# A change to a kernel

A Trainium2 kernel in raw Bass. Each change is traced through the code before it is run; then its result is given, and at the end why.

## The kernel

This version passes the check below. Parts that the changes do not touch are left out, as marked.

~~~python
from contextlib import ExitStack
import concourse.bass as bass
from concourse import mybir
F32, F16, I32, U32 = mybir.dt.float32, mybir.dt.float16, mybir.dt.int32, mybir.dt.uint32
ACT = mybir.ActivationFunctionType
ALU = mybir.AluOpType
AX_X = mybir.AxisListType.X
BIG = 1e30
BANK = 512
SLOT = 2 * BANK
SLOTS = 4
def item_plan(T, HEADS, FH, FC):
    plan = [(("edges",), "D"), (("bounds",), "D")]
    plan += [(("x0T", t), "AD"[t % 2]) for t in range(T)]
    plan += [(("xl1", t), "A") for t in range(T)]
    plan += [(("res1", t), "D") for t in range(T)]
    plan += [(("count", t), "D") for t in range(T)]
    for layer, heads in ((1, HEADS), (2, 1)):
        if layer == 2:
            plan += [(("h1T", t), "AD"[t % 2]) for t in range(T)]
            plan += [(("xl2", t), "A") for t in range(T)]
            plan += [(("res2", t), "D") for t in range(T)]
# ... lines 23 to 48 left out
def gnn_moe_kernel(nc, x, src, dst, g_W1, g_as1, g_ad1, g_b1, g_g1, g_be1, g_Wr1, g_br1, g_W2, g_as2, g_ad2,
                   g_b2, g_g2, g_be2, g_Wr2, g_br2, ln1_g, ln1_b, ln2_g, ln2_b, Wq, Wk, Wv, Wp, bp, Wg,
                   W1, b1, W2, b2, out):
    N, D = x.shape
    NE = src.shape[0]
    P = 125
    T = N // P
    HEADS, HID = g_as1.shape
    HC = HEADS * HID
    FH, _, HS = Wq.shape
    E, _, DF = W1.shape
    KD, KH = D // 128, HC // 128
    FC = FH * HS // 128
    G, J = 40, NE // (40 * P)
    assert T * P == N and G * J * P == NE and FC * 128 == FH * HS and HS == 64
    SCALE = float(D) ** -0.5
    EPS = 1e-5
    C, CW = 6, DF // 6
    CK = CW // 128
    assert CW == BANK and C % 2 == 0
    BR = 128
    NB = T + E - 1
# ... lines 71 to 74 left out
    for n, (_, who) in enumerate(plan):
        emptied.append((who, sum(w == who for _, w in plan[:n + 1])))
    hs_dram = nc.dram_tensor("sorted_tokens", [(NB + 1) * BR, D], F32, kind="Internal").ap()
    ys_dram = nc.dram_tensor("sorted_results", [(NB + 1) * BR, D], F32, kind="Internal").ap()
    with ExitStack() as ctx:
        def sem(name):
            return ctx.enter_context(nc.semaphore(name))
        SW = 6144
        area = ctx.enter_context(nc.sbuf_tensor("area", [128, 6 * SW], F32))
        TW, XW, CWD = KH * N, T * D, T * N
        low = ctx.enter_context(nc.sbuf_tensor("low", [128, TW + 2 * XW + CWD], F32))
        psum = ctx.enter_context(nc.psum_tensor("psum", [128, SLOTS * SLOT], F32))
        def A(slot, at, n, parts=128):
            return area[0:parts, slot * SW + at:slot * SW + at + n]
        def v3(ap, a):
            return ap.rearrange("p (a b) -> p a b", a=a)
        T_ = low[:, 0:TW]
        X_ = low[0:P, TW:TW + XW]
        S_ = low[0:P, TW + XW:TW + 2 * XW]
        C_ = low[0:P, TW + 2 * XW:TW + 2 * XW + CWD]
# ... lines 95 to 121 left out
        QT, KT = v3(A(5, 0, FC * N), FC), v3(A(3, 0, FC * N), FC)
# ... lines 123 to 131 left out
        w1_s = [v3(A(c, 0, KD * CW), KD) for c in range(C)]
        w2_s = [v3(A(c, KD * CW, CK * D), CK) for c in range(C)]
        xt = T_[:, 0:D]
        ht = v3(T_[:, D:D + KD * BR], KD)
        hid = [T_[:, 2 * D + i * CW:2 * D + (i + 1) * CW] for i in range(2)]
        hidT = [v3(T_[:, 2 * D + (2 + i) * CW:2 * D + (3 + i) * CW], CK) for i in range(2)]
        y_o = T_[:, 2 * D + 4 * CW:3 * D + 4 * CW]
        back = v3(C_[:, 0:3 * D], 3)
        back = [back[:, i, :] for i in range(3)] + [X_[:, 0:D], X_[:, D:2 * D]]
        smalls = ctx.enter_context(nc.sbuf_tensor("smalls", [128, 512], F32))
        carved = [0]
        def small(parts, *shape, dt=F32):
            n = 1
            for k in shape:
                n *= k
            v = smalls[0:parts, carved[0]:carved[0] + n]
            carved[0] += n
            assert carved[0] <= 512
            if dt is not F32:
                v = v.bitcast(dt)
            return v3(v, shape[0]) if len(shape) == 2 else v
        ident, ones = small(128, 128), small(128, 128)
# ... lines 154 to 157 left out
        cols = small(128, 4, KD)
        wg_s = small(128, KD, E)
        pos_i = small(P, T, dt=U32)
        tab = small(1, 3, E, dt=I32)
        nact, nblocks = small(1, 1, dt=I32), small(1, 1, dt=I32)
# ... lines 163 to 168 left out
        def scratch(parts, *shape):
            n = shape[0] * (shape[1] if len(shape) == 2 else 1)
            v = A(2, at2[0], n, parts)
            at2[0] += n
            assert at2[0] <= SW
            return v3(v, shape[0]) if len(shape) == 2 else v
        lg, sel, cum = scratch(P, T, E), scratch(P, T, E), scratch(P, T + 1, E)
        tmx, pos_f = scratch(P, T), scratch(P, T)
        iota8, desc8, zero8 = scratch(P, E), scratch(P, E), scratch(P, E)
        nblk, nblk_sum, start, active, active_sum, order, base8, junk8 = (scratch(P, E) for _ in range(8))
        match, prod, tab_f = scratch(1, E, E), scratch(1, E, E), scratch(1, 3, E)
        before = A(3, FC * N + N + D, P, P)
        selT = A(2, 0, N, E)
        b1T = T_[:, 4400:4400 + E * DF // 128]
# ... lines 183 to 199 left out
        y1_ok, routed, padded, scattered = sem("y1_ok"), sem("routed"), sem("padded"), sem("scattered")
        w1_in = [sem(f"w1_in{c}") for c in range(C)]
        w2_in = [sem(f"w2_in{c}") for c in range(C)]
        xt_in, xt_used, xtT, ht_ok = sem("xt_in"), sem("xt_used"), sem("xtT"), sem("ht_ok")
        hid_mm, hid_cp, hid_tr, hid_relu, hid_used = (sem(n) for n in ("hid_mm", "hid_cp", "hid_tr", "hid_relu", "hid_used"))
        y_cp, y_out = sem("y_cp"), sem("y_out")
        gathered = [sem(f"gathered{t}") for t in range(T)]
        final, stored, sel_ok = sem("final"), sem("stored"), sem("sel_ok")
        y_stored, all_stored = sem("y_stored"), sem("all_stored")
        def place(name, n=SLOT, parts=128):
            s = item[name] % SLOTS
            return psum[0:parts, s * SLOT:s * SLOT + n]
        def free(pe, name):
            if item[name] >= SLOTS:
                who, n = emptied[item[name] - SLOTS]
                pe.wait_ge(act_emptied if who == "A" else dve_emptied, n)
        def done(eng, name):
            eng.wait_ge(made, item[name] + 1)
        def was_emptied(eng, name):
            who, n = emptied[item[name]]
            eng.wait_ge(act_emptied if who == "A" else dve_emptied, n)
        def tview(name, k, n, parts=128):
            return v3(place(name, k * 128, parts), k)[:, :, 0:n]
        def bcast(row, parts):
            return bass.AP(tensor=row.tensor, offset=row.offset, ap=[[0, parts], [1, row.shape[0]]])
        def spread(ap, shape, keep):
            steps = [[0, shape[1]], [0, shape[2]]]
            steps[keep - 1] = [1, shape[keep]]
            return bass.AP(tensor=ap.tensor, offset=ap.offset, ap=[[ap.ap[0][0], shape[0]], *steps])
        block = ctx.enter_context(nc.Block())
        @block.sync
        def _(sp):
# ... lines 232 to 271 left out
            sp.dma_start(v3(b1_rows, 2), b1.rearrange("e f -> (e f)").rearrange("(a r c) -> r a c", a=2, c=128)).then_inc(late_in, 16)
            sp.wait_ge(routed, 1)
            n_active = sp.value_load(nact[0:1, 0:1], min_val=1, max_val=E)
            last_use = {0: ("OT", T - 1), 1: ("proj", T - 1), 2: ("b2sum", T - 1), 3: ("rank",), 4: ("gate",),
                        5: ("b2sum", T - 1)}
            with sp.Fori(0, n_active) as a:
                e = sp.value_load(tab[0:1, 0, bass.ds(a, 1)], min_val=0, max_val=E - 1)
                first = sp.value_load(tab[0:1, 2, bass.ds(a, 1)], min_val=0, max_val=NB - 1)
                for c in range(C):
                    done(sp, last_use[c])
                    if c == 5:
                        sp.wait_ge(scattered, 16 * T)
                    sp.wait_ge(hid_mm, first * C + (c + 1))
                    sp.dma_start(w1_s[c], W1[bass.ds(e, 1), :, c * CW:(c + 1) * CW]
                                 .rearrange("a (k p) n -> p (a k) n", p=128)).then_inc(w1_in[c], 16)
                    sp.wait_ge(hid_used, first * C + (c + 1))
                    sp.dma_start(w2_s[c], W2[bass.ds(e, 1), c * CW:(c + 1) * CW, :]
                                 .rearrange("a (k p) n -> p (a k) n", p=128)).then_inc(w2_in[c], 16)
            for t in range(T):
                sp.wait_ge(final, t + 2)
                sp.dma_start(out[t * P:(t + 1) * P, :], total[:, t, :]).then_inc(stored, 16)
            sp.wait_ge(stored, 16 * T)
        @block.gpsimd
        def _(pool):
            n = [0]
            def link(ins):
                n[0] += 1
                ins.then_inc(pstep, 1)
                pool.wait_ge(pstep, n[0])
# ... lines 301 to 310 left out
            pool.iota(g_i[:, 1:2], pattern=[[1, 1]], base=G, channel_multiplier=-1,
                      allow_small_or_imprecise_dtypes=True).then_inc(consts, 1)
            zeros = zero16.bitcast(F32)
            zsrc = bass.AP(tensor=zeros.tensor, offset=zeros.offset, ap=[[zeros.ap[0][0], 128], [0, NB + 1], [1, 256]])
# ... lines 315 to 318 left out
            def inverse_root(k):
                pool.wait_ge(var_ok, k + 1)
                link(pool.tensor_scalar(rstd, mv[:, :, 1], EPS, None, ALU.add))
                pool.tensor_tensor(rstd, rstd, half, ALU.pow).then_inc(rstd_ok, 1)
# ... lines 323 to 347 left out
            link(pool.iota(iota8, pattern=[[1, E]], base=0, channel_multiplier=0, allow_small_or_imprecise_dtypes=True))
# ... lines 349 to 354 left out
            for t in range(T):
                pool.indirect_dma_start(hs_dram, bass.IndirectOffsetOnAxis(ap=pos_i[:, t:t + 1], axis=0),
                                        n2[:, t, :], None).then_inc(scattered, 16)
            pool.wait_ge(scattered, 16 * T)
            was_emptied(pool, ("b1T",))
            pool.sem_inc(y_stored, 1)
            pool.dma_start(xt, hs_dram[0:BR, :]).then_inc(xt_in, 16)
            blocks = pool.value_load(nblocks[0:1, 0:1], min_val=1, max_val=NB)
            with pool.Fori(0, blocks) as b:
                pool.wait_ge(xt_used, b + 1)
                pool.dma_start(xt, hs_dram[bass.ds(b * BR + BR, BR), :]).then_inc(xt_in, 16)
                pool.wait_ge(y_cp, b + 2)
                pool.dma_start(ys_dram[bass.ds(b * BR, BR), :], y_o).then_inc(y_out, 16)
                pool.wait_ge(y_out, b * 16 + 16)
                pool.sem_inc(y_stored, 1)
            pool.wait_ge(xt_in, blocks * 16 + 16)
            pool.sem_inc(all_stored, 1)
            pool.wait_ge(all_stored, 1)
            pool.wait_ge(final, 1)
            for t in range(T):
# ... lines 375 to 377 left out
        def _(act):
            last = [-1]
            def emptied_by(name, ins):
                assert plan[item[name]][1] == "A" and item[name] > last[0]
                last[0] = item[name]
                ins.then_inc(act_emptied, 1)
            def copy(name, dst, src):
                done(act, name)
                emptied_by(name, act.activation(dst, src, ACT.Copy))
# ... lines 387 to 449 left out
            for t in range(T):
                if plan[item["h2T", t]][1] == "A":
# ... lines 452 to 455 left out
                    emptied_by(("h2T", t), ins)
            act.wait_ge(routed, 1)
            n_active = act.value_load(nact[0:1, 0:1], min_val=1, max_val=E)
            act.sem_inc(hid_cp, 2)
            act.sem_inc(y_cp, 1)
            with act.Fori(0, n_active) as a:
                nb = act.value_load(tab[0:1, 1, bass.ds(a, 1)], min_val=1, max_val=T)
                first = act.value_load(tab[0:1, 2, bass.ds(a, 1)], min_val=0, max_val=NB - 1)
                with act.Fori(0, nb) as i:
                    b = first + i
                    for c in range(C):
                        act.wait_ge(hid_mm, b * C + (C + c + 1))
                        act.wait_ge(hid_tr, b * C + (c + 1))
                        act.activation(hid[c % 2], psum[:, (c % 2) * BANK:(c % 2 + 1) * BANK],
                                       ACT.Copy).then_inc(hid_cp, 1)
                    act.wait_ge(hid_used, b * C + 2 * C)
                    act.wait_ge(y_stored, b + 1)
                    act.activation(v3(y_o, 2), v3(psum[:, 4 * BANK:6 * BANK], 2)[:, :, 0:D // 2],
                                   ACT.Copy).then_inc(y_cp, 1)
        @block.vector
        def _(dve):
            n = [0]
            def link(ins):
                n[0] += 1
                ins.then_inc(step, 1)
                dve.wait_ge(step, n[0])
            last = [-1]
            def emptied_by(name, ins):
                assert plan[item[name]][1] == "D" and item[name] > last[0]
                last[0] = item[name]
                ins.then_inc(dve_emptied, 1)
            def variance(k, view, width):
                if k:
                    dve.wait_ge(rstd_ok, k)
                for t in range(T):
                    for q in range(2):
                        ins = dve.bn_stats(stats[:, t, 6 * q:6 * q + 6], view[:, t, q * width // 2:(q + 1) * width // 2])
                link(ins)
                for t in range(T):
                    ins = dve.bn_aggr(mv[:, t, :], stats[:, t, :])
                ins.then_inc(var_ok, 1)
                dve.wait_ge(rstd_ok, k + 1)
            def normal(out_, in_, t):
                return dve.tensor_scalar(out_, in_, mv[:, t, 0:1], rstd[:, t:t + 1], ALU.subtract, ALU.mult)
# ... lines 500 to 532 left out
            def attention_values(layer, t, heads, width, xl, rows):
                was_emptied(dve, (f"xl{layer}", t))
                for h in range(heads):
                    for q, (row, a) in enumerate(zip(rows, (a_src, a_dst))):
                        junk = TW + (2 * h + q) * width
                        ins = dve.tensor_tensor_reduce(low[0:P, junk:junk + width], xl[:, t, h * width:(h + 1) * width],
                                                       row[:, h * width:(h + 1) * width], 1.0, 0.0, ALU.mult,
                                                       ALU.add, a[:, t, h:h + 1])
                link(ins)
# ... lines 542 to 564 left out
            def source_diagonals(layer, h):
                if (layer, h) != (1, 0):
                    done(dve, ("src_row", *((layer, h - 1) if h else (1, HEADS - 1))))
                for t in range(T):
                    ins = dve.tensor_scalar(diag_src[:, t * P:(t + 1) * P], ident[0:P, 0:P], a_src[:, t, h:h + 1],
                                            None, ALU.mult)
                ins.then_inc(row_ok, 1)
# ... lines 572 to 638 left out
            def affine_T(name, t, dst, g):
                if plan[item[name, t]][1] == "D":
                    done(dve, (name, t))
                    for k in range(KD):
                        ins = dve.tensor_scalar(dst[:, k, t * P:(t + 1) * P], tview((name, t), KD, P)[:, k, :],
                                                cols[:, g, k:k + 1], cols[:, g + 1, k:k + 1], ALU.mult, ALU.add)
                    emptied_by((name, t), ins)
# ... lines 646 to 672 left out
                    emptied_by(("OT", t), dve.tensor_copy(aT6[:, :, t * P:(t + 1) * P], tview(("OT", t), KD, P)))
# ... lines 674 to 676 left out
                emptied_by(("proj", t), dve.tensor_tensor(tok[:, t, :], place(("proj", t), D, P), tok[:, t, :], ALU.add))
# ... lines 678 to 686 left out
            emptied_by(("gate",), dve.tensor_copy(lg, v3(place(("gate",), T * E, P), T)))
            was_emptied(dve, ("gate",))
            def by_token(ap):
                return bass.AP(tensor=ap.tensor, offset=ap.offset, ap=[ap.ap[0], [1, T], [0, E]])
# ... lines 691 to 696 left out
            emptied_by(("rank",), dve.tensor_copy(cum, v3(place(("rank",), (T + 1) * E, P), T + 1)))
# ... lines 698 to 714 left out
            link(dve.tensor_tensor(match, spread(order, (1, E, E), 2), spread(iota8, (1, E, E), 1), ALU.is_equal))
            link(dve.tensor_tensor(match, match, spread(active, (1, E, E), 2), ALU.mult))
            for q, what in enumerate((iota8, nblk, start)):
                link(dve.tensor_tensor(prod, match, spread(what, (1, E, E), 2), ALU.mult))
                link(dve.tensor_reduce(tab_f[:, q, :], prod, AX_X, ALU.add))
            link(dve.tensor_copy(tab, tab_f))
            link(dve.tensor_copy(nblocks, nblk_sum[0:1, E - 1:E]))
            dve.tensor_copy(nact, active_sum[0:1, E - 1:E]).then_inc(routed, 1)
# ... lines 723 to 726 left out
                emptied_by(("b2sum", t), dve.tensor_tensor(total[:, t, :], place(("b2sum", t), D, P), total[:, t, :], ALU.add))
# ... lines 728 to 731 left out
            n_active = dve.value_load(nact[0:1, 0:1], min_val=1, max_val=E)
            dve.sem_inc(hid_relu, 2)
            dve.sem_inc(ht_ok, 1)
            with dve.Fori(0, n_active) as a:
                e = dve.value_load(tab[0:1, 0, bass.ds(a, 1)], min_val=0, max_val=E - 1)
                nb = dve.value_load(tab[0:1, 1, bass.ds(a, 1)], min_val=1, max_val=T)
                first = dve.value_load(tab[0:1, 2, bass.ds(a, 1)], min_val=0, max_val=NB - 1)
                with dve.Fori(0, nb) as i:
                    b = first + i
                    dve.wait_ge(xt_used, b + 1)
                    dve.wait_ge(hid_mm, b * C + C)
                    for k in range(KD):
                        ins = dve.tensor_scalar(ht[:, k, :], psum[:, 6 * BANK + k * BR:6 * BANK + (k + 1) * BR],
                                                cols[:, 2, k:k + 1], cols[:, 3, k:k + 1], ALU.mult, ALU.add)
                    ins.then_inc(ht_ok, 1)
                    for c in range(C):
                        dve.wait_ge(hid_tr, b * C + (c + 3))
                        dve.wait_ge(hid_used, b * C + (C + c - 1))
                        for j in range(CK):
                            ins = dve.tensor_scalar(
                                hidT[c % 2][:, j, :], psum[:, (2 + c % 2) * BANK + j * BR:(2 + c % 2) * BANK + (j + 1) * BR],
                                b1T[:, bass.ds(e * (C * CK) + (c * CK + j), 1)], 0.0, ALU.add, ALU.max)
                        ins.then_inc(hid_relu, 1)
# ... lines 755 to 758 left out
        def _(pe):
            def turn(name, k, tile):
                free(pe, name)
                w = tile.shape[-1] // k
                parts = tile.shape[0]
                for q in range(k):
                    ins = pe.transpose(place(name)[0:w, q * 128:q * 128 + parts], tile[:, q * w:(q + 1) * w],
                                       ident[0:parts, 0:parts])
                ins.then_inc(made, 1)
            def product(name, k, left, right, width, parts):
                free(pe, name)
                at = 0
                while at < width:
                    w = min(BANK, width - at)
                    for q in range(k):
                        ins = pe.matmul(place(name)[0:parts, at:at + w], left(q), right(q)[:, at:at + w],
                                        start=(q == 0), stop=(q == k - 1))
                    at += w
                ins.then_inc(made, 1)
# ... lines 778 to 916 left out
            was_emptied(pe, ("b2sum", T - 1))
            pe.wait_ge(routed, 1)
            n_active = pe.value_load(nact[0:1, 0:1], min_val=1, max_val=E)
            pe.sem_inc(hid_tr, 2)
            pe.sem_inc(hid_mm, C)
            pe.sem_inc(hid_used, C)
            with pe.Fori(0, n_active) as a:
                nb = pe.value_load(tab[0:1, 1, bass.ds(a, 1)], min_val=1, max_val=T)
                first = pe.value_load(tab[0:1, 2, bass.ds(a, 1)], min_val=0, max_val=NB - 1)
                with pe.Fori(0, nb) as i:
                    b = first + i
                    pe.wait_ge(xt_in, b * 16 + 16)
                    pe.wait_ge(ht_ok, b + 1)
                    for k in range(KD):
                        ins = pe.transpose(psum[:, 6 * BANK + k * BR:6 * BANK + (k + 1) * BR],
                                           xt[:, k * 128:(k + 1) * 128], ident)
                    ins.then_inc(xt_used, 1)
                    pe.wait_ge(ht_ok, b + 2)
                    def first_product(c):
                        pe.wait_ge(w1_in[c], a * 16 + 16)
                        pe.wait_ge(hid_cp, b * C + (c + 1))
                        for k in range(KD):
                            ins = pe.matmul(psum[:, (c % 2) * BANK:(c % 2 + 1) * BANK], ht[:, k, :], w1_s[c][:, k, :],
                                            start=(k == 0), stop=(k == KD - 1))
                        ins.then_inc(hid_mm, 1)
                    first_product(0)
                    for c in range(C):
                        if c + 1 < C:
                            first_product(c + 1)
                        pe.wait_ge(hid_cp, b * C + (c + 3))
                        pe.wait_ge(hid_relu, b * C + (c + 1))
                        for j in range(CK):
                            ins = pe.transpose(psum[:, (2 + c % 2) * BANK + j * BR:(2 + c % 2) * BANK + (j + 1) * BR],
                                               hid[c % 2][:, j * 128:(j + 1) * 128], ident)
                        ins.then_inc(hid_tr, 1)
                        pe.wait_ge(w2_in[c], a * 16 + 16)
                        pe.wait_ge(hid_relu, b * C + (c + 3))
                        if c == 0:
                            pe.wait_ge(y_cp, b + 1)
                        for j in range(CK):
                            for q in range(2):
                                ins = pe.matmul(psum[:, (4 + q) * BANK:(4 + q) * BANK + D // 2], hidT[c % 2][:, j, :],
                                                w2_s[c][:, j, q * D // 2:(q + 1) * D // 2],
                                                start=(c == 0 and j == 0), stop=(c == C - 1 and j == CK - 1))
                        ins.then_inc(hid_used, 1)
_INS = ['x', 'src', 'dst', 'L0_gnn_W1', 'L0_gnn_a_src1', 'L0_gnn_a_dst1', 'L0_gnn_b1', 'L0_gnn_g1', 'L0_gnn_be1',
# ... lines 963 to 966 left out
_OUTS = [((625, 768), 'float32')]
def kernel(**inputs):
# ... lines 969 to 974 left out
    for name in _INS:
        a = _np.ascontiguousarray(inputs[name])
        arrays[f"in_{name}_dram"] = a
        args.append(nc.dram_tensor(f"in_{name}_dram", a.shape, _mybir.dt.from_np(a.dtype), kind="ExternalInput").ap())
    for i, (shape, dtype) in enumerate(_OUTS):
        dt = _mybir.dt.from_np(_np.dtype(dtype))
        args.append(nc.dram_tensor(f"out_{i}_dram", shape, dt, kind="ExternalOutput").ap())
# ... lines 982 to 986 left out
~~~

## The check

Each version is built for the chip and then run in the instruction-level simulator with its race detector on. The run must end, and the outputs must be finite and agree with the reference within bounds. A version can fail by a data race, a semaphore race, a deadlock, NaN or inf, wrong values, a read of memory that it has not written, or a refusal by the build. The simulator fills memory that was never written with NaN and refuses most reads of bytes that still belong to an earlier tile.

## Change 1, to the kernel above

~~~diff
--- before.py
+++ after.py
@@ -74,8 +74,8 @@
     emptied = []
     for n, (_, who) in enumerate(plan):
         emptied.append((who, sum(w == who for _, w in plan[:n + 1])))
-    hs_dram = nc.dram_tensor("sorted_tokens", [(NB + 1) * BR, D], F32, kind="Internal").ap()
-    ys_dram = nc.dram_tensor("sorted_results", [(NB + 1) * BR, D], F32, kind="Internal").ap()
+    hs_dram = nc.dram_tensor("sorted_tokens", [(NB + 2) * BR, D], F32, kind="Internal").ap()
+    ys_dram = nc.dram_tensor("sorted_results", [(NB + 2) * BR, D], F32, kind="Internal").ap()
     with ExitStack() as ctx:
         def sem(name):
             return ctx.enter_context(nc.semaphore(name))
@@ -129,16 +129,37 @@
         h2T = v3(A(4, 0, KD * N), KD)
         b2_s = A(2, 4096, D, E)
         b1_rows = A(2, 4096 + D, 2 * 128, 96)
-        w1_s = [v3(A(c, 0, KD * CW), KD) for c in range(C)]
-        w2_s = [v3(A(c, KD * CW, CK * D), CK) for c in range(C)]
+        W1W, W2W = KD * CW // 2, CK * D // 2
+        w1_s = [[v3(A(c, q * W1W, W1W).bitcast(F16), KD) for q in range(2)] for c in range(C)]
+        w2_s = [[v3(A(c, 2 * W1W + q * W2W, W2W).bitcast(F16), CK) for q in range(2)] for c in range(C)]
+        RING = 4
+        raw = [low[:, at:at + W1W] for at in (TW, TW + W1W, TW + 2 * XW, TW + 2 * XW + W1W)]
+        assert W1W == W2W and 2 * W1W + D <= XW and 2 * W1W <= CWD
+        y_o = low[:, TW + 2 * W1W:TW + 2 * W1W + D]
         xt = T_[:, 0:D]
-        ht = v3(T_[:, D:D + KD * BR], KD)
-        hid = [T_[:, 2 * D + i * CW:2 * D + (i + 1) * CW] for i in range(2)]
-        hidT = [v3(T_[:, 2 * D + (2 + i) * CW:2 * D + (3 + i) * CW], CK) for i in range(2)]
-        y_o = T_[:, 2 * D + 4 * CW:3 * D + 4 * CW]
-        back = v3(C_[:, 0:3 * D], 3)
-        back = [back[:, i, :] for i in range(3)] + [X_[:, 0:D], X_[:, D:2 * D]]
-        smalls = ctx.enter_context(nc.sbuf_tensor("smalls", [128, 512], F32))
+        turned = v3(xt, KD)
+        at_t = [D]
+        def carve(n):
+            at_t[0] += n
+            assert at_t[0] <= 4400
+            return T_[:, at_t[0] - n:at_t[0]]
+        ht = [v3(carve(D // 2).bitcast(F16), KD) for _ in range(2)]
+        hid = [carve(CW) for _ in range(2)]
+        relu = carve(CW)
+        hidT = [[v3(carve(CW // 2).bitcast(F16), CK) for _ in range(2)] for _ in range(2)]
+        UNITS = [(w, c, q) for s in range(1, C + 2) for w, c in ((1, s - 1), (2, s - 2)) if 0 <= c < C
+                 for q in range(2)]
+        U = len(UNITS)
+        unit_of = {key: u for u, key in enumerate(UNITS)}
+        assert U % RING == 0
+        back = [low[0:P, TW + 2 * XW + q * D:TW + 2 * XW + (q + 1) * D] for q in range(4)] + [X_[:, 0:D]]
+        def unit_parts(u):
+            w, c, q = UNITS[u]
+            n = (KD if w == 1 else CK) // 2
+            return [part[:, q * n:(q + 1) * n, :] for part in (w1_s if w == 1 else w2_s)[c]]
+        def raw_view(u):
+            return v3(raw[u % RING], (KD if UNITS[u][0] == 1 else CK) // 2)
+        smalls = ctx.enter_context(nc.sbuf_tensor("smalls", [128, 528], F32))
         carved = [0]
         def small(parts, *shape, dt=F32):
             n = 1
@@ -146,7 +167,7 @@
                 n *= k
             v = smalls[0:parts, carved[0]:carved[0] + n]
             carved[0] += n
-            assert carved[0] <= 512
+            assert carved[0] <= 528
             if dt is not F32:
                 v = v.bitcast(dt)
             return v3(v, shape[0]) if len(shape) == 2 else v
@@ -158,8 +179,8 @@
         cols = small(128, 4, KD)
         wg_s = small(128, KD, E)
         pos_i = small(P, T, dt=U32)
-        tab = small(1, 3, E, dt=I32)
-        nact, nblocks = small(1, 1, dt=I32), small(1, 1, dt=I32)
+        tab = small(1, 4, NB, dt=I32)
+        nblocks = small(1, 1, dt=I32)
         at3 = 4096 + 2 * N + 4 * J * G
         g_i, mm_s, v_b = A(3, at3, 2, G), A(3, at3 + 2, 2, G), A(3, at3 + 4, 2 * T, G)
         h_a, h_b = A(3, at3 + 14, 1, G), A(3, at3 + 15, 1, G)
@@ -176,7 +197,7 @@
         tmx, pos_f = scratch(P, T), scratch(P, T)
         iota8, desc8, zero8 = scratch(P, E), scratch(P, E), scratch(P, E)
         nblk, nblk_sum, start, active, active_sum, order, base8, junk8 = (scratch(P, E) for _ in range(8))
-        match, prod, tab_f = scratch(1, E, E), scratch(1, E, E), scratch(1, 3, E)
+        block_no, match, prod, tab_f = scratch(1, NB), scratch(1, NB, E), scratch(1, NB, E), scratch(1, 4, NB)
         before = A(3, FC * N + N + D, P, P)
         selT = A(2, 0, N, E)
         b1T = T_[:, 4400:4400 + E * DF // 128]
@@ -198,14 +219,17 @@
         epi_a, epi_b, epi_c = sem("epi_a"), sem("epi_b"), sem("epi_c")
         sc_exp = sem("sc_exp")
         y1_ok, routed, padded, scattered = sem("y1_ok"), sem("routed"), sem("padded"), sem("scattered")
-        w1_in = [sem(f"w1_in{c}") for c in range(C)]
-        w2_in = [sem(f"w2_in{c}") for c in range(C)]
+        raw_in = [sem(f"raw_in{q}") for q in range(RING)]
+        high_ok, low_ok = sem("high_ok"), sem("low_ok")
+        relu_ok, hthi_ok = sem("relu_ok"), sem("hthi_ok")
+        turned_ok = sem("turned_ok")
         xt_in, xt_used, xtT, ht_ok = sem("xt_in"), sem("xt_used"), sem("xtT"), sem("ht_ok")
         hid_mm, hid_cp, hid_tr, hid_relu, hid_used = (sem(n) for n in ("hid_mm", "hid_cp", "hid_tr", "hid_relu", "hid_used"))
+        hidhi_ok = sem("hidhi_ok")
         y_cp, y_out = sem("y_cp"), sem("y_out")
         gathered = [sem(f"gathered{t}") for t in range(T)]
         final, stored, sel_ok = sem("final"), sem("stored"), sem("sel_ok")
-        y_stored, all_stored = sem("y_stored"), sem("all_stored")
+        all_stored = sem("all_stored")
         def place(name, n=SLOT, parts=128):
             s = item[name] % SLOTS
             return psum[0:parts, s * SLOT:s * SLOT + n]
@@ -226,6 +250,37 @@
             steps = [[0, shape[1]], [0, shape[2]]]
             steps[keep - 1] = [1, shape[keep]]
             return bass.AP(tensor=ap.tensor, offset=ap.offset, ap=[[ap.ap[0][0], shape[0]], *steps])
+        AHEAD = 3
+        def group(convert, a, b, g):
+            for w, c in ((1, g - 1), (2, g - 2)):
+                if 0 <= c < C:
+                    convert(a, b, w, c)
+        def expert_blocks(eng, convert, first_tokens, block_steps):
+            blocks = eng.value_load(nblocks[0:1, 0:1], min_val=1, max_val=NB)
+            first_tokens(0)
+            for g in range(1, AHEAD + 1):
+                group(convert, 0, 0, g)
+            with eng.Fori(0, blocks) as b:
+                e = eng.value_load(tab[0:1, 0, bass.ds(b, 1)], min_val=0, max_val=E - 1)
+                a = eng.value_load(tab[0:1, 1, bass.ds(b, 1)], min_val=0, max_val=E - 1)
+                is_first = eng.value_load(tab[0:1, 2, bass.ds(b, 1)], min_val=0, max_val=1)
+                new_next = eng.value_load(tab[0:1, 3, bass.ds(b, 1)], min_val=0, max_val=1)
+                SPLIT = C - AHEAD + 2
+                with eng.If(is_first > 0):
+                    for s_ in range(SPLIT):
+                        block_steps(b, e, s_)
+                        if s_ >= 1:
+                            group(convert, a, b, s_ + AHEAD)
+                with eng.Else():
+                    for s_ in range(SPLIT):
+                        block_steps(b, e, s_)
+                with eng.If(new_next > 0):
+                    for s_ in range(SPLIT, C + 2):
+                        block_steps(b, e, s_)
+                        group(convert, a + 1, b + 1, s_ - SPLIT + 1)
+                with eng.Else():
+                    for s_ in range(SPLIT, C + 2):
+                        block_steps(b, e, s_)
         block = ctx.enter_context(nc.Block())
         @block.sync
         def _(sp):
@@ -271,22 +326,22 @@
             sp.dma_start(b2_s, b2).then_inc(late_in, 16)
             sp.dma_start(v3(b1_rows, 2), b1.rearrange("e f -> (e f)").rearrange("(a r c) -> r a c", a=2, c=128)).then_inc(late_in, 16)
             sp.wait_ge(routed, 1)
-            n_active = sp.value_load(nact[0:1, 0:1], min_val=1, max_val=E)
-            last_use = {0: ("OT", T - 1), 1: ("proj", T - 1), 2: ("b2sum", T - 1), 3: ("rank",), 4: ("gate",),
-                        5: ("b2sum", T - 1)}
-            with sp.Fori(0, n_active) as a:
-                e = sp.value_load(tab[0:1, 0, bass.ds(a, 1)], min_val=0, max_val=E - 1)
-                first = sp.value_load(tab[0:1, 2, bass.ds(a, 1)], min_val=0, max_val=NB - 1)
-                for c in range(C):
-                    done(sp, last_use[c])
-                    if c == 5:
-                        sp.wait_ge(scattered, 16 * T)
-                    sp.wait_ge(hid_mm, first * C + (c + 1))
-                    sp.dma_start(w1_s[c], W1[bass.ds(e, 1), :, c * CW:(c + 1) * CW]
-                                 .rearrange("a (k p) n -> p (a k) n", p=128)).then_inc(w1_in[c], 16)
-                    sp.wait_ge(hid_used, first * C + (c + 1))
-                    sp.dma_start(w2_s[c], W2[bass.ds(e, 1), c * CW:(c + 1) * CW, :]
-                                 .rearrange("a (k p) n -> p (a k) n", p=128)).then_inc(w2_in[c], 16)
+            blocks = sp.value_load(nblocks[0:1, 0:1], min_val=1, max_val=NB)
+            done(sp, ("b2sum", T - 1))
+            sp.wait_ge(final, 1)
+            with sp.Fori(0, blocks) as b:
+                e = sp.value_load(tab[0:1, 0, bass.ds(b, 1)], min_val=0, max_val=E - 1)
+                a = sp.value_load(tab[0:1, 1, bass.ds(b, 1)], min_val=0, max_val=E - 1)
+                is_first = sp.value_load(tab[0:1, 2, bass.ds(b, 1)], min_val=0, max_val=1)
+                with sp.If(is_first > 0):
+                    for u, (w, c, q) in enumerate(UNITS):
+                        sp.wait_ge(low_ok, a * U + (u + 1))
+                        if w == 1:
+                            half_chunk = W1[bass.ds(e, 1), q * D // 2:(q + 1) * D // 2, c * CW:(c + 1) * CW]
+                        else:
+                            half_chunk = W2[bass.ds(e, 1), c * CW + q * CW // 2:c * CW + (q + 1) * CW // 2, :]
+                        sp.dma_start(raw_view(u), half_chunk.rearrange("a (k p) n -> p (a k) n", p=128))\
+                            .then_inc(raw_in[u % RING], 16)
             for t in range(T):
                 sp.wait_ge(final, t + 2)
                 sp.dma_start(out[t * P:(t + 1) * P, :], total[:, t, :]).then_inc(stored, 16)
@@ -311,7 +366,7 @@
             pool.iota(g_i[:, 1:2], pattern=[[1, 1]], base=G, channel_multiplier=-1,
                       allow_small_or_imprecise_dtypes=True).then_inc(consts, 1)
             zeros = zero16.bitcast(F32)
-            zsrc = bass.AP(tensor=zeros.tensor, offset=zeros.offset, ap=[[zeros.ap[0][0], 128], [0, NB + 1], [1, 256]])
+            zsrc = bass.AP(tensor=zeros.tensor, offset=zeros.offset, ap=[[zeros.ap[0][0], 128], [0, NB + 2], [1, 256]])
             for rows in (hs_dram, ys_dram):
                 for c in range(0, D, 256):
                     pool.dma_start(rows.rearrange("(q p) n -> p q n", p=BR)[:, :, c:c + 256],
@@ -345,6 +400,7 @@
             link(pool.affine_select(out=before, in_=before, compare_op=ALU.is_gt, fill=0.0,
                                     base=0, pattern=[[1, P]], channel_multiplier=-1))
             link(pool.memset(zero8, 0.0))
+            link(pool.iota(block_no, pattern=[[1, NB]], base=0, channel_multiplier=0, allow_small_or_imprecise_dtypes=True))
             link(pool.iota(iota8, pattern=[[1, E]], base=0, channel_multiplier=0, allow_small_or_imprecise_dtypes=True))
             pool.iota(desc8, pattern=[[-1, E]], base=E, channel_multiplier=0,
                       allow_small_or_imprecise_dtypes=True).then_inc(consts, 1)
@@ -356,19 +412,6 @@
                 pool.indirect_dma_start(hs_dram, bass.IndirectOffsetOnAxis(ap=pos_i[:, t:t + 1], axis=0),
                                         n2[:, t, :], None).then_inc(scattered, 16)
             pool.wait_ge(scattered, 16 * T)
-            was_emptied(pool, ("b1T",))
-            pool.sem_inc(y_stored, 1)
-            pool.dma_start(xt, hs_dram[0:BR, :]).then_inc(xt_in, 16)
-            blocks = pool.value_load(nblocks[0:1, 0:1], min_val=1, max_val=NB)
-            with pool.Fori(0, blocks) as b:
-                pool.wait_ge(xt_used, b + 1)
-                pool.dma_start(xt, hs_dram[bass.ds(b * BR + BR, BR), :]).then_inc(xt_in, 16)
-                pool.wait_ge(y_cp, b + 2)
-                pool.dma_start(ys_dram[bass.ds(b * BR, BR), :], y_o).then_inc(y_out, 16)
-                pool.wait_ge(y_out, b * 16 + 16)
-                pool.sem_inc(y_stored, 1)
-            pool.wait_ge(xt_in, blocks * 16 + 16)
-            pool.sem_inc(all_stored, 1)
             pool.wait_ge(all_stored, 1)
             pool.wait_ge(final, 1)
             for t in range(T):
@@ -455,23 +498,54 @@
                                              ACT.Identity, scale=cols[:, 2, k:k + 1], bias=cols[:, 3, k:k + 1])
                     emptied_by(("h2T", t), ins)
             act.wait_ge(routed, 1)
-            n_active = act.value_load(nact[0:1, 0:1], min_val=1, max_val=E)
+            was_emptied(act, ("b2sum", T - 1))
             act.sem_inc(hid_cp, 2)
             act.sem_inc(y_cp, 1)
-            with act.Fori(0, n_active) as a:
-                nb = act.value_load(tab[0:1, 1, bass.ds(a, 1)], min_val=1, max_val=T)
-                first = act.value_load(tab[0:1, 2, bass.ds(a, 1)], min_val=0, max_val=NB - 1)
-                with act.Fori(0, nb) as i:
-                    b = first + i
-                    for c in range(C):
-                        act.wait_ge(hid_mm, b * C + (C + c + 1))
-                        act.wait_ge(hid_tr, b * C + (c + 1))
-                        act.activation(hid[c % 2], psum[:, (c % 2) * BANK:(c % 2 + 1) * BANK],
-                                       ACT.Copy).then_inc(hid_cp, 1)
+            def high_parts(a, b, w, c):
+                if c == C - 1:
+                    act.wait_ge(scattered, 16 * T)
+                for q in range(2):
+                    u = unit_of[w, c, q]
+                    act.wait_ge(raw_in[u % RING], a * (U // RING * 16) + (u // RING + 1) * 16)
+                    act.wait_ge(hid_mm if w == 1 else hid_used, b * C + (c + 1))
+                    act.activation(unit_parts(u)[0], raw_view(u), ACT.Copy).then_inc(high_ok, 1)
+            def tokens_high(b):
+                act.wait_ge(turned_ok, b + 1)
+                act.wait_ge(hid_mm, b * C + C)
+                act.activation(ht[0], turned, ACT.Copy).then_inc(hthi_ok, 1)
+            def block_steps(b, e, s_):
+                if s_ < C:
+                    act.wait_ge(hid_mm, b * C + (C + s_ + 1))
+                    act.wait_ge(hid_tr, b * C + (s_ + 1))
+                    act.activation(hid[s_ % 2], psum[:, (s_ % 2) * BANK:(s_ % 2 + 1) * BANK],
+                                   ACT.Copy).then_inc(hid_cp, 1)
+                if s_ == C:
+                    tokens_high(b + 1)
+                if 1 <= s_ <= C:
+                    c = s_ - 1
+                    act.wait_ge(relu_ok, b * C + (c + 1))
+                    act.wait_ge(hid_used, b * C + (C + c - 1))
+                    act.activation(hidT[c % 2][0], v3(relu, CK), ACT.Copy).then_inc(hidhi_ok, 1)
+                if s_ == C + 1:
                     act.wait_ge(hid_used, b * C + 2 * C)
-                    act.wait_ge(y_stored, b + 1)
+                    act.wait_ge(y_out, b * 16 + 16)
                     act.activation(v3(y_o, 2), v3(psum[:, 4 * BANK:6 * BANK], 2)[:, :, 0:D // 2],
                                    ACT.Copy).then_inc(y_cp, 1)
+                    act.wait_ge(ht_ok, b + 2)
+                    act.dma_start(xt, hs_dram[bass.ds(b * BR + 2 * BR, BR), :]).then_inc(xt_in, 16)
+                    act.wait_ge(y_cp, b + 2)
+                    act.dma_start(ys_dram[bass.ds(b * BR, BR), :], y_o).then_inc(y_out, 16)
+            act.wait_ge(scattered, 16 * T)
+            act.dma_start(xt, hs_dram[0:BR, :]).then_inc(xt_in, 16)
+            def first_tokens(b):
+                tokens_high(b)
+                act.wait_ge(ht_ok, b + 1)
+                act.dma_start(xt, hs_dram[BR:2 * BR, :]).then_inc(xt_in, 16)
+            act.sem_inc(y_out, 16)
+            expert_blocks(act, high_parts, first_tokens, block_steps)
+            blocks = act.value_load(nblocks[0:1, 0:1], min_val=1, max_val=NB)
+            act.wait_ge(xt_in, blocks * 16 + 32)
+            act.sem_inc(all_stored, 1)
         @block.vector
         def _(dve):
             n = [0]
@@ -712,14 +786,21 @@
                 link(dve.tensor_tensor_reduce(junk8, cum[:, t, :], sel[:, t, :], 1.0, 0.0, ALU.mult, ALU.add,
                                               pos_f[:, t:t + 1]))
             link(dve.tensor_copy(pos_i, pos_f))
-            link(dve.tensor_tensor(match, spread(order, (1, E, E), 2), spread(iota8, (1, E, E), 1), ALU.is_equal))
-            link(dve.tensor_tensor(match, match, spread(active, (1, E, E), 2), ALU.mult))
-            for q, what in enumerate((iota8, nblk, start)):
-                link(dve.tensor_tensor(prod, match, spread(what, (1, E, E), 2), ALU.mult))
+            def over(ap, keep):
+                return spread(ap, (1, NB, E), keep)
+            link(dve.tensor_tensor(match, over(block_no, 1), over(start, 2), ALU.is_ge))
+            link(dve.tensor_tensor(prod, over(block_no, 1), over(nblk_sum, 2), ALU.is_lt))
+            link(dve.tensor_tensor(match, match, prod, ALU.mult))
+            for q, what in enumerate((iota8, order)):
+                link(dve.tensor_tensor(prod, match, over(what, 2), ALU.mult))
                 link(dve.tensor_reduce(tab_f[:, q, :], prod, AX_X, ALU.add))
+            link(dve.tensor_tensor(prod, over(block_no, 1), over(start, 2), ALU.is_equal))
+            link(dve.tensor_tensor(prod, prod, match, ALU.mult))
+            link(dve.tensor_reduce(tab_f[:, 2, :], prod, AX_X, ALU.add))
+            link(dve.tensor_copy(tab_f[:, 3, NB - 1:NB], zero8[0:1, 0:1]))
+            link(dve.tensor_copy(tab_f[:, 3, 0:NB - 1], tab_f[:, 2, 1:NB]))
             link(dve.tensor_copy(tab, tab_f))
-            link(dve.tensor_copy(nblocks, nblk_sum[0:1, E - 1:E]))
-            dve.tensor_copy(nact, active_sum[0:1, E - 1:E]).then_inc(routed, 1)
+            dve.tensor_copy(nblocks, nblk_sum[0:1, E - 1:E]).then_inc(routed, 1)
             done(dve, ("selT",))
             emptied_by(("selT",), dve.tensor_copy(v3(selT, T), tview(("selT",), T, P, E)))
             for t in range(T):
@@ -729,29 +810,46 @@
                 ins = dve.tensor_tensor(total[:, t, :], total[:, t, :], tok[:, t, :], ALU.add)
             link(ins)
             dve.sem_inc(final, 1)
-            n_active = dve.value_load(nact[0:1, 0:1], min_val=1, max_val=E)
             dve.sem_inc(hid_relu, 2)
-            dve.sem_inc(ht_ok, 1)
-            with dve.Fori(0, n_active) as a:
-                e = dve.value_load(tab[0:1, 0, bass.ds(a, 1)], min_val=0, max_val=E - 1)
-                nb = dve.value_load(tab[0:1, 1, bass.ds(a, 1)], min_val=1, max_val=T)
-                first = dve.value_load(tab[0:1, 2, bass.ds(a, 1)], min_val=0, max_val=NB - 1)
-                with dve.Fori(0, nb) as i:
-                    b = first + i
-                    dve.wait_ge(xt_used, b + 1)
-                    dve.wait_ge(hid_mm, b * C + C)
-                    for k in range(KD):
-                        ins = dve.tensor_scalar(ht[:, k, :], psum[:, 6 * BANK + k * BR:6 * BANK + (k + 1) * BR],
-                                                cols[:, 2, k:k + 1], cols[:, 3, k:k + 1], ALU.mult, ALU.add)
-                    ins.then_inc(ht_ok, 1)
-                    for c in range(C):
-                        dve.wait_ge(hid_tr, b * C + (c + 3))
-                        dve.wait_ge(hid_used, b * C + (C + c - 1))
-                        for j in range(CK):
-                            ins = dve.tensor_scalar(
-                                hidT[c % 2][:, j, :], psum[:, (2 + c % 2) * BANK + j * BR:(2 + c % 2) * BANK + (j + 1) * BR],
-                                b1T[:, bass.ds(e * (C * CK) + (c * CK + j), 1)], 0.0, ALU.add, ALU.max)
-                        ins.then_inc(hid_relu, 1)
+            dve.sem_inc(low_ok, RING)
+            def low_parts(a, b, w, c):
+                for q in range(2):
+                    u = unit_of[w, c, q]
+                    dve.wait_ge(high_ok, a * U + (u + 1))
+                    high_, low_ = unit_parts(u)
+                    dve.tensor_tensor(low_, raw_view(u), high_, ALU.subtract).then_inc(low_ok, 1)
+            def turn_in(b):
+                dve.wait_ge(xt_used, b + 1)
+                for k in range(KD):
+                    ins = dve.tensor_scalar(turned[:, k, :], psum[:, 6 * BANK + k * BR:6 * BANK + (k + 1) * BR],
+                                            cols[:, 2, k:k + 1], cols[:, 3, k:k + 1], ALU.mult, ALU.add)
+                ins.then_inc(turned_ok, 1)
+            def tokens_low(b):
+                dve.wait_ge(hthi_ok, b + 1)
+                dve.tensor_tensor(ht[1], turned, ht[0], ALU.subtract).then_inc(ht_ok, 1)
+            def first_tokens(b):
+                turn_in(b)
+                tokens_low(b)
+            def block_steps(b, e, s_):
+                if s_ == 3:
+                    turn_in(b + 1)
+                if 1 <= s_ <= C:
+                    c = s_ - 1
+                    dve.wait_ge(hid_tr, b * C + (c + 3))
+                    dve.wait_ge(hidhi_ok, b * C + (c + 1))
+                    dve.wait_ge(hid_relu, b * C + (c + 2))
+                    for j in range(CK):
+                        ins = dve.tensor_scalar(
+                            relu[:, j * BR:(j + 1) * BR], psum[:, (2 + c % 2) * BANK + j * BR:(2 + c % 2) * BANK + (j + 1) * BR],
+                            b1T[:, bass.ds(e * (C * CK) + (c * CK + j), 1)], 0.0, ALU.add, ALU.max)
+                    ins.then_inc(relu_ok, 1)
+                    if c == C - 1:
+                        tokens_low(b + 1)
+                    dve.wait_ge(hidhi_ok, b * C + (c + 2))
+                    dve.tensor_tensor(hidT[c % 2][1], v3(relu, CK), hidT[c % 2][0],
+                                      ALU.subtract).then_inc(hid_relu, 1)
+            dve.sem_inc(hidhi_ok, 1)
+            expert_blocks(dve, low_parts, first_tokens, block_steps)
             for t in range(T):
                 dve.wait_ge(gathered[t], 16)
                 dve.tensor_tensor(total[:, t, :], total[:, t, :], back[t], ALU.add).then_inc(final, 1)
@@ -916,49 +1014,61 @@
                 product(("b2sum", t), 1, lambda k: selT[:, t * P:(t + 1) * P], lambda k: b2_s, D, P)
             was_emptied(pe, ("b2sum", T - 1))
             pe.wait_ge(routed, 1)
-            n_active = pe.value_load(nact[0:1, 0:1], min_val=1, max_val=E)
+            blocks = pe.value_load(nblocks[0:1, 0:1], min_val=1, max_val=NB)
             pe.sem_inc(hid_tr, 2)
             pe.sem_inc(hid_mm, C)
             pe.sem_inc(hid_used, C)
-            with pe.Fori(0, n_active) as a:
-                nb = pe.value_load(tab[0:1, 1, bass.ds(a, 1)], min_val=1, max_val=T)
-                first = pe.value_load(tab[0:1, 2, bass.ds(a, 1)], min_val=0, max_val=NB - 1)
-                with pe.Fori(0, nb) as i:
-                    b = first + i
-                    pe.wait_ge(xt_in, b * 16 + 16)
-                    pe.wait_ge(ht_ok, b + 1)
+            PARTS = ((0, 0), (0, 1), (1, 0))
+            def turn_tokens(b):
+                pe.wait_ge(xt_in, b * 16 + 16)
+                for k in range(KD):
+                    ins = pe.transpose(psum[:, 6 * BANK + k * BR:6 * BANK + (k + 1) * BR],
+                                       xt[:, k * 128:(k + 1) * 128], ident)
+                ins.then_inc(xt_used, 1)
+            turn_tokens(0)
+            with pe.Fori(0, blocks) as b:
+                a = pe.value_load(tab[0:1, 1, bass.ds(b, 1)], min_val=0, max_val=E - 1)
+                def first_product(c):
+                    if c == 0:
+                        pe.wait_ge(ht_ok, b + 1)
+                    pe.wait_ge(low_ok, a * U + (RING + unit_of[1, c, 1] + 1))
+                    pe.wait_ge(hid_cp, b * C + (c + 1))
                     for k in range(KD):
-                        ins = pe.transpose(psum[:, 6 * BANK + k * BR:6 * BANK + (k + 1) * BR],
-                                           xt[:, k * 128:(k + 1) * 128], ident)
-                    ins.then_inc(xt_used, 1)
-                    pe.wait_ge(ht_ok, b + 2)
-                    def first_product(c):
-                        pe.wait_ge(w1_in[c], a * 16 + 16)
-                        pe.wait_ge(hid_cp, b * C + (c + 1))
-                        for k in range(KD):
-                            ins = pe.matmul(psum[:, (c % 2) * BANK:(c % 2 + 1) * BANK], ht[:, k, :], w1_s[c][:, k, :],
-                                            start=(k == 0), stop=(k == KD - 1))
-                        ins.then_inc(hid_mm, 1)
-                    first_product(0)
-                    for c in range(C):
-                        if c + 1 < C:
-                            first_product(c + 1)
-                        pe.wait_ge(hid_cp, b * C + (c + 3))
-                        pe.wait_ge(hid_relu, b * C + (c + 1))
-                        for j in range(CK):
-                            ins = pe.transpose(psum[:, (2 + c % 2) * BANK + j * BR:(2 + c % 2) * BANK + (j + 1) * BR],
-                                               hid[c % 2][:, j * 128:(j + 1) * 128], ident)
-                        ins.then_inc(hid_tr, 1)
-                        pe.wait_ge(w2_in[c], a * 16 + 16)
-                        pe.wait_ge(hid_relu, b * C + (c + 3))
-                        if c == 0:
-                            pe.wait_ge(y_cp, b + 1)
-                        for j in range(CK):
+                        for x_, w_ in PARTS:
+                            ins = pe.matmul(psum[:, (c % 2) * BANK:(c % 2 + 1) * BANK], ht[x_][:, k, :],
+                                            w1_s[c][w_][:, k, :], start=(k == 0 and x_ + w_ == 0),
+                                            stop=(k == KD - 1 and x_ == 1))
+                    ins.then_inc(hid_mm, 1)
+                def turn_hidden(c):
+                    pe.wait_ge(hid_cp, b * C + (c + 3))
+                    pe.wait_ge(hid_relu, b * C + (c + 1))
+                    for j in range(CK):
+                        ins = pe.transpose(psum[:, (2 + c % 2) * BANK + j * BR:(2 + c % 2) * BANK + (j + 1) * BR],
+                                           hid[c % 2][:, j * 128:(j + 1) * 128], ident)
+                    ins.then_inc(hid_tr, 1)
+                def second_product(c):
+                    pe.wait_ge(low_ok, a * U + (RING + unit_of[2, c, 1] + 1))
+                    pe.wait_ge(hid_relu, b * C + (c + 3))
+                    if c == 0:
+                        pe.wait_ge(y_cp, b + 1)
+                    for j in range(CK):
+                        for x_, w_ in PARTS:
                             for q in range(2):
-                                ins = pe.matmul(psum[:, (4 + q) * BANK:(4 + q) * BANK + D // 2], hidT[c % 2][:, j, :],
-                                                w2_s[c][:, j, q * D // 2:(q + 1) * D // 2],
-                                                start=(c == 0 and j == 0), stop=(c == C - 1 and j == CK - 1))
-                        ins.then_inc(hid_used, 1)
+                                ins = pe.matmul(psum[:, (4 + q) * BANK:(4 + q) * BANK + D // 2],
+                                                hidT[c % 2][x_][:, j, :],
+                                                w2_s[c][w_][:, j, q * D // 2:(q + 1) * D // 2],
+                                                start=(c == 0 and j == 0 and x_ + w_ == 0),
+                                                stop=(c == C - 1 and j == CK - 1 and x_ == 1))
+                    ins.then_inc(hid_used, 1)
+                for s_ in range(C + 2):
+                    if s_ < C:
+                        first_product(s_)
+                    if 1 <= s_ <= C:
+                        turn_hidden(s_ - 1)
+                    if s_ == 3:
+                        turn_tokens(b + 1)
+                    if s_ >= 2:
+                        second_product(s_ - 2)
 _INS = ['x', 'src', 'dst', 'L0_gnn_W1', 'L0_gnn_a_src1', 'L0_gnn_a_dst1', 'L0_gnn_b1', 'L0_gnn_g1', 'L0_gnn_be1',
         'L0_gnn_Wr1', 'L0_gnn_br1', 'L0_gnn_W2', 'L0_gnn_a_src2', 'L0_gnn_a_dst2', 'L0_gnn_b2', 'L0_gnn_g2',
         'L0_gnn_be2', 'L0_gnn_Wr2', 'L0_gnn_br2', 'L0_ffn_ln1_g', 'L0_ffn_ln1_b', 'L0_ffn_ln2_g', 'L0_ffn_ln2_b',
~~~

### Trace

1. Hunks in order.
- Internal DRAM: `hs_dram` and `ys_dram` grow to NB + 2 blocks.
- Carving: fp16 high/low pairs `w1_s`, `w2_s`, `ht`, `hidT`; fp32 `raw` ring of 4; new `relu`; `turned` aliases `xt`; `y_o` and `back` move; `smalls` is 528 wide.
- Tables: `tab` becomes 4 x NB, `nact` goes, scratch tables grow.
- Semaphores: `raw_in`, `high_ok`, `low_ok`, `relu_ok`, `hthi_ok`, `turned_ok` and `hidhi_ok` arrive; `w1_in`, `w2_in` and `y_stored` go.
- `expert_blocks` interleaves conversions with block steps under `If`.
- sync: half-chunk loads into `raw`.
- gpsimd: NB + 2 zero blocks, `block_no`, and its block loop with token loads and result stores removed.
- scalar: high parts, token loads, result stores, `all_stored`.
- vector: per-block tables, low parts, turned tokens.
- tensor: three products per pair, software pipelined.

2. Sizes. D = 768, C = 6, CW = 512, KD = 6, CK = 4, T = 5. `W1W` = 6*512/2 = 1536 and `W2W` = 4*768/2 = 1536, so the assert holds. 2*1536 + 768 = 3840 = `XW`. 2*1536 = 3072 fits `CWD` = 3125. The carve in `T_` ends at 768 + 768 + 1024 + 512 + 1024 = 4096, below 4400, where `b1T` starts. `smalls` grows 64 bytes per partition. `area` takes 147456 bytes; `KH` depends on a shape not printed, so the total cannot be formed.

3. Unit order. `UNITS` has 24 entries: (1,0), then (1,1),(2,0), up to (1,5),(2,4), then (2,5), each with two halves. Groups 1 to 3 come before the loop. With `SPLIT` = 5, steps 1 to 4 convert groups 4 to 7, and steps 5 to 7 convert groups 1 to 3 of the next expert. This matches the loads' order.

4. Does the raw ring block or overwrite? `low_ok` starts at 4. Load u waits `a * U + (u + 1)`: u = 0 needs 1, and u = 4 needs 5, which is unit 0's subtraction. Unit 23 needs 24, unit 19's subtraction. The scalar engine waits `raw_in` at `a*96 + (u//4 + 1)*16`. Each slot's next load waits for its previous reader, so one DMA at a time uses each semaphore. The ring is ordered.

5. Are converted weights overwritten early? `high_parts` waits `hid_mm` (or `hid_used`) at `b * C + (c + 1)`. With initial 6, product c of block b-1 gives 6 + 6(b-1) + c + 1 = 6b + c + 1. The low half follows `high_ok`. Earlier contents are covered by `was_emptied(act, ("b2sum", T - 1))`, plus `scattered` for c = 5.

6. Token path. Block 0: `turn_tokens(0)` waits `xt_in` 16 and transposes; the vector engine writes `turned` after `xt_used` 1; the scalar engine writes `ht[0]`; the vector engine writes `ht[1]` and raises `ht_ok`; only then is the next `xt` DMA issued. In block b, `tokens_high(b+1)` waits `hid_mm` at (b+2)*6, which is the last first product of block b. PSUM banks 6 and 7 are rewritten at step 3, after `ht_ok` b+1. The last row read is block NB - 1 + 2 = NB + 1, inside NB + 2 blocks.

7. Hidden path. `relu` for c waits `hidhi_ok` 6b + c + 1 (initial 1, so copy c-1 is done) and `hid_relu` 6b + c + 2 (initial 2, so subtraction c-1 is done). `hidT[c%2]` waits `hid_used` 6b + 6 + c - 1, which is product c-2. The transposes wait `hid_relu` 6b + c + 1, which is chunk c-2. All these reuses are closed.

8. Is there a cycle? At step 3 the vector engine waits for `turn_tokens(b+1)`. The tensor engine first needs group 4, converted at step 1, and `hid_relu` 6b + 3, raised at step 1. `turn_hidden(2)` needs the copy of chunk 2, at scalar step 2. At step 6 the scalar engine does `tokens_high` before waiting on `relu_ok`, while the vector engine raises `relu_ok` before `tokens_low`; both advance. No cycle appears.

9. Matmul flags. `start` holds only at k = 0 with pair (0,0), and per bank in the second product. `stop` holds only on the last k or j with pair (1,0). Operands are both fp16. The dropped low-by-low term is tiny.

10. Tables. `match` keeps start <= block < `nblk_sum`; an expert without blocks matches nothing. Column 3 is column 2 shifted by one, with zero last. The layout reads as intended.

11. The removed gpsimd loop held these waits: `xt_used`, `y_cp`, `pool.wait_ge(y_out, b * 16 + 16)` after every store, and then `xt_in`. The old `y_out` wait came after the store of the same block, so `all_stored` implied that every result had landed. Which line now does that?

12. `act.sem_inc(y_out, 16)` seeds 16. Block b waits `y_out` at 16b + 16 before writing `y_o`, so it covers stores up to block b-1. Block b then issues `act.dma_start(ys_dram[...], y_o).then_inc(y_out, 16)`. For blocks = 1: the wait is 16, met by the seed; the store brings it to 32; nothing waits for 32. For blocks = n, the last wait is 16n and the last store makes 16n + 16. No printed wait has that value.

13. After the loop come `act.wait_ge(xt_in, blocks * 16 + 32)` and `act.sem_inc(all_stored, 1)`. The `xt_in` total is 16 + 16 + 16*blocks, so this counts only token loads. Could it order the store as well? The final token load is issued before the final store, and the Trainium skill's DMA page says that two DMAs through the same engine are not ordered; only the full completion count shows that data has landed. The store is issued after that load, and nothing waits for the last count of its own semaphore, so nothing covers it.

14. The reader: gpsimd passes `pool.wait_ge(all_stored, 1)` and `pool.wait_ge(final, 1)`. `final` 1 is raised before the expert loop. Its gathers lie in left-out lines 375 to 377, which the diff does not alter. They feed `back` and `gathered` from the sorted results, and `blocks` no longer exists on that engine for a runtime-sized wait. The final block holds rows of the last active expert, so a gather over `ys_dram` meets that store.

15. Ranking: the pipeline, ring and aliases close. The last block's DRAM store to `ys_dram` stays unordered with the gathers on every routing. Stale zeros could also give wrong values, but the detector should report the unordered pair first. The forecast is a data race.

Verdict before the run: it fails with a data race (chance of passing: 6 in 100).

### Result

The version failed with a data race.

~~~text
RaceCondition: Single-core race (core 0)
READ(sorted_results) without proper synchronization with prior op WRITE(sorted_results) that updates y_out to 160, but this READ only waited on y_out >= 144. Both are SDMA packets (numbered per (queue, engine) ring, over the whole run, in the order their producers registered them): prior is packets on HWDGE queue of Activation (qActDynamicHW) engines 0,1,2,3,4,5,6,7,8,9,10,11,12,13,14,15 (#19 on engine 0); current is packet #15 on SWDGE queue 0 (qPoolDynamic) engine 1: different DMA queues, and nothing but a waited semaphore orders packets across queues. Remedy: wait the earlier DMA's semaphor [cut]
Prior Instruction I-1604 : ACT DMACopy out=[dt.float32@sorted_results_set:R[Activation_tmp_1602][[768, 128], [1, 768]], R64[Activation_bcreg1_lo:Activation_bcreg1_hi]] in=[dt.float32@low_set+8072:[[15805, 128], [1, 768]], R64[Activation_bcreg1_lo:Activation_bcreg1_hi]] queue=qActDynamicHW mode=Copy oob_is_err=True cce_op=AluOpType.bypass single_packet=False ant_dge_precooked=True  update:S[y_out]+=16
Current Instruction I-530 :  PL DMACopy out=[dt.float32@low_set+5000:[[15805, 125], [1, 768]]] in=[dt.float32@sorted_results_set:[[768, 1792], [1, 768]], dt.uint32@smalls_set+464:[[528, 125], [1, 1]], R[Pool_last_index_528]] queue=qPoolDynamic mode=Copy oob_is_err=True cce_op=AluOpType.bypass single_packet=False ant_dge_precooked=False  update:S[gathered4]+=16
~~~

## Trying a fix

Steps 12 and 13 found it: with 9 blocks the final scalar store raises `y_out` to 160, while 144 is the scalar engine's wait inside block 8. The Pool gather's read inherits only that through `all_stored`. The repair must count the last store before `act.sem_inc(all_stored, 1)`.

~~~diff
--- before.py
+++ after.py
@@ -546,4 +546,5 @@
             blocks = act.value_load(nblocks[0:1, 0:1], min_val=1, max_val=NB)
             act.wait_ge(xt_in, blocks * 16 + 32)
+            act.wait_ge(y_out, blocks * 16 + 16)
             act.sem_inc(all_stored, 1)
         @block.vector
~~~

The seed of 16 plus 16 per block makes exactly `blocks * 16 + 16`, which is 160 here, so the new wait ends and covers every store before the gathers. It adds no cycle, because the stores wait for nothing on Pool. The `back` views reuse `raw`, but its last readers precede the final `hid_used` count that the scalar engine waits for. Later gather or output faults could still be hidden; that risk looks small. Chance of passing: 92 in 100.

The patched version passed the check.

The run confirms that the added wait closes the reported race and that no second fault shows on these inputs; the patched version was not run on a chip. The patch cures the fault. It gives up only the overlap of the last store with the release of Pool. The forecast's "the stores wait for nothing on Pool" is false: `act.wait_ge(scattered, 16 * T)` waits for Pool's scatters, though Pool issues them before waiting on `all_stored`.

## Why change 1 failed

The deciding rule is that only a waited semaphore orders packets on different DMA queues. The message says so, and the Trainium skill's DMA page agrees that only the full completion count shows landed data.

Before the change, Pool's own loop waited for each store after issuing it, with no seed, so its later gathers were ordered behind the last one.

With change 1 nothing waits for the last store, so a chip could gather old rows of the last block (not run).

The trace in hindsight. The forecast of a data race was right. Steps 11 to 14 decided it, and they hold: the removed per-store wait, the seed that shifts the count by one store, the `xt_in` wait that counts loads only, and the gather as reader.

Step 14 leaned on the left-out gather lines; the message now shows that gather reading `sorted_results`. No run showed the stale zeros of step 15 as wrong values.

To carry over. When a store loop moves to another engine and its completion wait moves ahead of the store with a seeded semaphore, compare the last value waited with the last value produced, and check that the final store is waited for before its reader can start.
